# A change to a kernel

A Trainium2 kernel in raw Bass for eight cores. Each change is traced through the code before it is run; then its result is given, and at the end why.

## The inputs

From the reference program:

~~~python
kernel_name = 'mk_sandwich_d1_jaxref_r8_7ac624'
~~~

The reference program's inputs, by name, type and shape, before any split over the cores:

~~~text
L0_attn_hidden_states: float32 [4, 256, 512]
L0_attn_Wq: float32 [4096, 512]
L0_attn_Wk_down: float32 [256, 512]
L0_attn_Wv_down: float32 [256, 512]
L0_attn_Wk_up: float32 [1024, 256]
L0_attn_Wv_up: float32 [1024, 256]
L0_attn_Wo: float32 [512, 4096]
L0_ffn_gate_w: float32 [16, 512]
L0_ffn_w_gate_up: float32 [16, 256, 512]
L0_ffn_w_down: float32 [16, 512, 128]
L0_ffn_shared_w_gate_up: float32 [1024, 512]
L0_ffn_shared_w_down: float32 [512, 512]
~~~

## The kernel

This version passes the check below.

~~~python
from contextlib import ExitStack
import concourse.bass as bass
from concourse import mybir
ALU = mybir.AluOpType
ACT = mybir.ActivationFunctionType
AX_X = mybir.AxisListType.X
F32 = mybir.dt.float32
F32R = mybir.dt.float32r
P = 128
EPS = 1e-5
MASKED = -1e30
N_CORES = 8
B, S, HID = 4, 256, 512
OWN, BLOCK = 128, 64
CH = HID // P
NG, HPG, D = 8, 4, 128
LAT = 64
UPC = 2
KT = S // P
EARLY, LATE = slice(0, P), slice(P, P + S)
NE, INTER, SHARED = 16, 128, 512
N_SHARED_PAIRS = SHARED // INTER // 2
PAIRS = N_SHARED_PAIRS + NE // 2
QUARTER = 512
RAW_SLOTS, CUT_SLOTS = 6, 5
PROJECTED = [((), ())] * 2 + [((i,), (i,)) for i in range(NG - 4)] + [((NG - 4,), (NG - 4, NG - 3)), ((NG - 2,), (NG - 2,))]
def weight_stream():
    stream = [("q", 0), ("lat", 0), ("q", 1), ("k", 0), ("v", 0)]
    for i in range(NG):
        stream += [("o", j) for j in PROJECTED[i][0] + PROJECTED[i][1]]
        if i + 2 < NG:
            stream.append(("q", i + 2))
    stream += [("o", NG - 1), ("gu", 0)]
    for u in range(PAIRS):
        if u + 1 < PAIRS:
            stream.append(("gu", u + 1))
        if u >= 1:
            stream.append(("dn", u - 1))
    stream.append(("dn", PAIRS - 1))
    return list(dict.fromkeys(stream))
STREAM = weight_stream()
AT = {what: c for c, what in enumerate(STREAM)}
def quarters(c):
    return 2 if STREAM[c][0] == "dn" else 4
BY_QUARTERS = 2
def piece_quarters(c):
    return 1 if c < BY_QUARTERS else 2
WHOLE = ("k", "v")
CUT = [c for c, (what, _) in enumerate(STREAM) if what not in WHOLE]
RING_AT = {c: n for n, c in enumerate(CUT)}
PIECES = [(c, q) for c in CUT for q in range(0, quarters(c), piece_quarters(c))]
PIECE_AT = {(c, q + j): n for n, (c, q) in enumerate(PIECES) for j in range(piece_quarters(c))}
def pieces_to(what):
    return sum(c <= AT[what] for c, _ in PIECES)
TO_CUT = [("q", i + 3) for i in range(NG - 3)] + [("o", NG - 3), ("o", NG - 1), ("gu", 0)]
FFN_TO_CUT = [("gu", 3)] + [("dn", u) for u in range(1, PAIRS - 2)] + [("dn", PAIRS - 1)] * 2
WARM_START, WARM_FIRST, WARM_MIDDLE = 9, 15, 23
def build_program(nc, x, mask_in, w_q, w_lat, w_k, w_v, w_o, w_gate, w_gu, w_dn, out):
    dram = {"q": w_q, "o": w_o, "gu": w_gu, "dn": w_dn, "lat": w_lat, "k": w_k, "v": w_v}
    with ExitStack() as top:
        def sem(name):
            return top.enter_context(nc.semaphore(name))
        stages = []
        def allocators(stack):
            stages.append(stack)
            def tensor(name, shape, dt=F32):
                return stack.enter_context(nc.sbuf_tensor(name, shape, dt))
            return tensor, lambda name, shape: (tensor(f"{name}_hi", shape, F32R), tensor(f"{name}_lo", shape, F32R))
        def free():
            stages.pop().close()
        def fp(t):
            return t.bitcast(F32)
        psS = top.enter_context(nc.psum_tensor("psS", [P, 2, 512], F32))
        psT = top.enter_context(nc.psum_tensor("psT", [P, 2, 512], F32))
        psO = top.enter_context(nc.psum_tensor("psO", [P, 512], F32))
        psQ = top.enter_context(nc.psum_tensor("psQ", [P, 512], F32))
        psX = top.enter_context(nc.psum_tensor("psX", [P, 512], F32))
        psW = top.enter_context(nc.psum_tensor("psW", [P, 512], F32))
        bank_x = [psT[:, 0, :], psT[:, 1, :]]
        bank_lat = [psS[:, 0, :], psS[:, 1, :], psO[:], psW[:]]
        bank_k = [psT[:, 0, :], psT[:, 1, :]]
        bank_v = [psO[:], psW[:], psW[:], psW[:]]
        bank_gu = [psS[:, 0, :], psS[:, 1, :]]
        bank_hid = [psT[:, 0, 0:2 * OWN], psT[:, 1, 0:2 * OWN]]
        bank_y = psO[:]
        bank_x1 = [psX[:, 0:2 * P], psQ[:, 0:2 * P]]
        bank_logits = psW[:, 0:NE]
        sb, cut_pair = allocators(top)
        raw = [sb(f"raw{i}", [P, 4 * QUARTER]) for i in range(RAW_SLOTS)]
        cut_hi, cut_lo = zip(*[cut_pair(f"cut{i}", [P, 4 * QUARTER]) for i in range(CUT_SLOTS)])
        ident = sb("ident", [P, P])
        neg_half = sb("neg_half", [P, 1])
        waiter = sb("waiter", [P, 2])
        mask = sb("mask", [P, P + S])
        x_own, xn_own = sb("x_own", [P, HID]), sb("xn_own", [P, HID])
        xT_hi, xT_lo = cut_pair("xT", [P, CH, S])
        bn = sb("bn", [P, 5, 6])
        mean_var = sb("mean_var", [P, 5, 2])
        veps = sb("veps", [P, 5])
        rstd = sb("rstd", [P, 5])
        shift = sb("shift", [P, 2])
        q_sb = sb("q_sb", [P, HPG * D])
        q_turned = sb("q_turned", [P, 2, HPG, BLOCK])
        smax, nmax = sb("smax", [P, 4]), sb("nmax", [P, 4])
        rsum, rinv = sb("rsum", [P, 4]), sb("rinv", [P, 4])
        w_g = sb("w_g", [P, CH, NE])
        rank = sb("rank", [P, NE])
        gate_p, left, first, second = (sb(n, [P, NE]) for n in ("gate_p", "left", "first", "second"))
        comb = sb("comb", [P, NE])
        top1, top2, low_rank = (sb(n, [P, 1]) for n in ("top1", "top2", "low_rank"))
        tmax, tsum, tinv = (sb(n, [P, 1]) for n in ("tmax", "tsum", "tinv"))
        sb, cut_pair = allocators(ExitStack())
        lat = sb("lat", [P, 2, 2 * UPC, S])[:, :, 0:UPC, :]
        x_other, xn_other = sb("x_other", [P, HID]), sb("xn_other", [P, HID])
        free()
        sb, cut_pair = allocators(ExitStack())
        o_cut = {slot: cut_pair(f"o{slot}", [P, HPG, OWN]) for slot in (1, 2, 0)}
        o_hi, o_lo = zip(*[o_cut[slot] for slot in range(3)])
        pT = sb("pT", [P, 3 * 2 * P])
        probs = sb("probs", [P, 2, P + S])
        k_t = sb("k_t", [P, NG, S])
        v_t = sb("v_t", [P, KT, NG * D])
        free()
        sb, cut_pair = allocators(ExitStack())
        x1 = sb("x1", [P, HID])
        x1T = sb("x1T", [P, CH, OWN])
        y_mid = sb("y_mid", [P, HID])
        silu = sb("silu", [P, 2, 2 * INTER])
        hid = sb("hid", [P, 2, 2 * INTER])
        hid_hi, hid_lo = cut_pair("hid", [P, 2, 2 * OWN])
        free()
        x_in, xn = (x_own, x_other), (xn_own, xn_other)
        x_landed = [sem(f"x_landed{i}") for i in range(2)]
        mask_landed = sem("mask_landed")
        gate_landed = sem("gate_landed")
        first_landed = [[sem(f"first_landed{c}_{q}") for q in range(4)] for c in range(BY_QUARTERS)]
        raw_landed = [sem(f"raw_landed{i}") for i in range(RAW_SLOTS)]
        out_stored = sem("out_stored")
        const_step, consts_ready = sem("const_step"), sem("consts_ready")
        hi_done, cut_done = sem("hi_done"), sem("cut_done")
        stat_step, veps_done, rstd_done = sem("stat_step"), sem("veps_done"), sem("rstd_done")
        normed = sem("normed")
        turn_mm, xT_hi_done, xT_lo_done = sem("turn_mm"), sem("xT_hi_done"), sem("xT_lo_done")
        lat_mm, lat_even_done, lat_odd_done = sem("lat_mm"), sem("lat_even_done"), sem("lat_odd_done")
        k_mm, k_done = sem("k_mm"), sem("k_done")
        v_mm, v_done = sem("v_mm"), sem("v_done")
        q_mm, q_sb_done, qT_mm = sem("q_mm"), sem("q_sb_done"), sem("qT_mm")
        q_done = sem("q_done")
        score_mm, score_max, nmax_done = sem("score_mm"), sem("score_max"), sem("nmax_done")
        exp_done, rinv_done, prob_done = sem("exp_done"), sem("rinv_done"), sem("prob_done")
        pT_mm, pT_done = sem("pT_mm"), sem("pT_done")
        o_mm, o_hi_done, o_lo_done = sem("o_mm"), sem("o_hi_done"), sem("o_lo_done")
        w_mm = sem("w_mm")
        x1_added, x1_shifted = sem("x1_added"), sem("x1_shifted")
        x1T_done, router_mm, router_exp, router_step = sem("x1T_done"), sem("router_mm"), sem("router_exp"), sem("router_step")
        gu_mm, silu_done, hid_done = sem("gu_mm"), sem("silu_done"), sem("hid_done")
        hT_mm, hid_hi_done, hid_lo_done = sem("hT_mm"), sem("hid_hi_done"), sem("hid_lo_done")
        d_mm = sem("d_mm")
        y_centred, y_added = sem("y_centred"), sem("y_added")
        def landed(c, q):
            if c < len(first_landed):
                return first_landed[c][q], 16
            slot = c % RAW_SLOTS
            return raw_landed[slot], 16 * (c // RAW_SLOTS + (slot >= len(first_landed)))
        def used_up(c):
            what, i = STREAM[c]
            return {"q": (q_mm, i + 1), "lat": (lat_mm, 4), "k": (k_mm, NG), "v": (v_mm, 4), "o": (w_mm, i + 1),
                    "gu": (gu_mm, i + 1), "dn": (d_mm, i + 1)}[what]
        def is_cut(c, q):
            return cut_done, PIECE_AT[c, q] + 1
        def raw_piece(c, q):
            return raw[c % RAW_SLOTS][:, q * QUARTER:(q + piece_quarters(c)) * QUARTER]
        def cut_piece(slots, c, q):
            return slots[RING_AT[c] % CUT_SLOTS][:, q * QUARTER:(q + piece_quarters(c)) * QUARTER]
        def lat_view(bank, e):
            return bank[LAT * e:LAT * e + LAT, 0:S].rearrange("p (t a c r) -> p r a c t", a=2, c=UPC, r=2)
        X0, X1, A, R, Y = range(5)
        STAT_STEPS = 2
        block = top.enter_context(nc.Block())
        @block.sync
        def _(sp):
            def chunk(c):
                before = c - RAW_SLOTS
                if before >= 0 and STREAM[before][0] in WHOLE:
                    sp.wait_ge(*used_up(before))
                elif before >= 0:
                    sp.wait_ge(cut_done, sum(k <= before for k, _ in PIECES))
                what, i = STREAM[c]
                cols = quarters(c) * QUARTER
                slot = c % RAW_SLOTS
                sp.dma_start(raw[slot][:, 0:cols], dram[what][i]).then_inc(raw_landed[slot], 16)
            sp.dma_start(x_in[0][:], x[0:P]).then_inc(x_landed[0], 16)
            for c in range(len(first_landed)):
                for q in range(4):
                    at = slice(q * QUARTER, (q + 1) * QUARTER)
                    sp.dma_start(raw[c][:, at], dram[STREAM[c][0]][0][:, at]).then_inc(first_landed[c][q], 16)
                    if c == 0 and q == 0:
                        sp.dma_start(x_in[1][:], x[P:2 * P]).then_inc(x_landed[1], 16)
            for c in range(len(first_landed), len(STREAM)):
                chunk(c)
                if c == AT["k", 0]:
                    sp.dma_start(mask[:], mask_in).then_inc(mask_landed, 16)
                if c == RAW_SLOTS:
                    sp.dma_start(w_g[:], w_gate.rearrange("p (c e) -> p c e", c=CH)).then_inc(gate_landed, 16)
            sp.wait_ge(y_added, 1)
            sp.dma_start(out[:, 0:HID // 2], xn[0][:, 0:HID // 2]).then_inc(out_stored, 16)
            sp.wait_ge(out_stored, 32)
        @block.gpsimd
        def _(pool):
            nc.gpsimd.memset(ident[:], 0.0).then_inc(const_step, 1)
            nc.gpsimd.memset(neg_half[:], -0.5).then_inc(const_step, 1)
            pool.wait_ge(const_step, 2)
            nc.gpsimd.affine_select(out=ident[:], in_=ident[:], compare_op=ALU.not_equal, fill=1.0, base=0,
                                    pattern=[[-1, P]], channel_multiplier=1).then_inc(consts_ready, 1)
            def deviation(row):
                pool.wait_ge(veps_done, row + 1)
                nc.gpsimd.tensor_tensor(rstd[:, row:row + 1], veps[:, row:row + 1], neg_half[:],
                                        ALU.pow).then_inc(rstd_done, 1)
            for row in (X0, X1, A, R, Y):
                deviation(row)
        @block.tensor
        def _(pe):
            def three(dst, hi_l, lo_l, hi_r, lo_r, start, stop):
                nc.tensor.matmul(dst, hi_l, hi_r, start=start, stop=False)
                nc.tensor.matmul(dst, hi_l, lo_r, start=False, stop=False)
                return nc.tensor.matmul(dst, lo_l, hi_r, start=False, stop=stop)
            def three_each(dst, pairs, low_ready, start, stop):
                for n, (hi_l, _, (hi_r, lo_r)) in enumerate(pairs):
                    nc.tensor.matmul(dst, hi_l, hi_r, start=start and n == 0, stop=False)
                    nc.tensor.matmul(dst, hi_l, lo_r, start=False, stop=False)
                pe.wait_ge(*low_ready)
                for n, (_, lo_l, (hi_r, _)) in enumerate(pairs):
                    mm = nc.tensor.matmul(dst, lo_l, hi_r, start=False, stop=stop and n == len(pairs) - 1)
                return mm
            def weights(c, cols):
                pe.wait_ge(*is_cut(c, cols.start // QUARTER))
                slot = RING_AT[c] % CUT_SLOTS
                return cut_hi[slot][:, cols], cut_lo[slot][:, cols]
            def whole(c, cols):
                pe.wait_ge(*landed(c, 0))
                return raw[c % RAW_SLOTS][:, cols]
            def keep_warm(n):
                for _ in range(n):
                    nc.tensor.matmul(psX[:, 0:P], ident[:], ident[:], start=True, stop=True)
            def turn_x(t):
                for c in range(CH):
                    if t == 0 and c % 2 == 0:
                        pe.wait_ge(normed, 1 + c // 2)
                    if t == 1 and c == 0:
                        pe.wait_ge(normed, 3)
                    mm = nc.tensor.transpose(bank_x[t][:, c * P:(c + 1) * P], xn[t][:, c * P:(c + 1) * P], ident[:])
                mm.then_inc(turn_mm, 1)
            def queries(g, chs=range(CH)):
                if g:
                    pe.wait_ge(q_sb_done, g)
                if g in (2, 3):
                    pe.wait_ge(k_done, 2 * g + 2)
                pe.wait_ge(xT_hi_done, 1)
                for c in chs:
                    term = (xT_hi[:, c, 0:OWN], xT_lo[:, c, 0:OWN],
                            weights(AT["q", g], slice(c * QUARTER, (c + 1) * QUARTER)))
                    mm = three_each(psQ[:], [term], (xT_lo_done, 1), c == 0, c == CH - 1)
                    if c == CH - 1:
                        mm.then_inc(q_mm, 1)
            def turn_queries(g):
                pe.wait_ge(q_sb_done, g + 1)
                if g:
                    pe.wait_ge(q_done, g)
                for h in range(HPG):
                    mm = nc.tensor.transpose(psX[:, h * P:(h + 1) * P], q_sb[:, h * D:(h + 1) * D], ident[:])
                mm.then_inc(qT_mm, 1)
            def latents():
                pe.wait_ge(xT_lo_done, 2)
                for c, j in [(c, j) for js in ((0, 1), (2, 3)) for c in range(CH) for j in js]:
                    hi, lo = weights(AT["lat", 0], slice(c * QUARTER + j * P, c * QUARTER + (j + 1) * P))
                    mm = three(bank_lat[j][:, 0:S], hi, lo, xT_hi[:, c, :], xT_lo[:, c, :], c == 0, c == CH - 1)
                    if c == CH - 1:
                        mm.then_inc(lat_mm, 1)
            def latents_ready():
                pe.wait_ge(lat_even_done, 8)
                pe.wait_ge(lat_odd_done, 8)
            def keys(g, bank):
                for c in range(UPC):
                    at = c * NG * D + g * D
                    mm = nc.tensor.matmul(bank, whole(AT["k", 0], slice(at, at + D)), lat[:, 0, c, :],
                                          start=c == 0, stop=c == UPC - 1)
                mm.then_inc(k_mm, 1)
            def early_keys(g):
                latents_ready()
                if g >= 2:
                    pe.wait_ge(k_done, g - 1)
                keys(g, bank_k[g % 2][:, 0:S])
            def late_keys(g):
                pe.wait_ge(q_sb_done, g // 2)
                for j in range(2):
                    keys(g + j, psQ[:, j * S:(j + 1) * S])
            def values(n):
                t, half = n % 2, n // 2
                if n >= 2:
                    pe.wait_ge(v_done, n)
                for c in range(UPC):
                    at = c * NG * D + half * QUARTER
                    mm = nc.tensor.matmul(bank_v[n], lat[:, 1, c, t * P:(t + 1) * P],
                                          whole(AT["v", 0], slice(at, at + QUARTER)), start=c == 0, stop=c == UPC - 1)
                mm.then_inc(v_mm, 1)
            def scores(g):
                pe.wait_ge(q_done, g + 1)
                pe.wait_ge(k_done, g + 1)
                if g:
                    pe.wait_ge(score_max, 4 * g)
                for pair in range(2):
                    heads = slice(2 * pair, 2 * pair + 2)
                    nc.tensor.matmul(psS[:, pair, EARLY], q_turned[:, 0, heads, :], k_t[:, g, 0:P], start=True, stop=True)
                    nc.tensor.matmul(psS[:, pair, LATE], q_turned[:, 1, heads, :], k_t[:, g, :], start=True,
                                     stop=True).then_inc(score_mm, 1)
            def turn_probs(g):
                pe.wait_ge(prob_done, 4 * g + 4)
                if g:
                    pe.wait_ge(pT_done, g)
                else:
                    pe.wait_ge(k_done, 4)
                for pair in range(2):
                    to = pair * P
                    nc.tensor.transpose(psT[:, 0, to:to + P], probs[:, pair, 0:P], ident[:])
                    nc.tensor.transpose(psT[:, 0, 2 * P + to:3 * P + to], probs[:, pair, P:2 * P], ident[:])
                    mm = nc.tensor.transpose(psT[:, 1, to:to + P], probs[:, pair, 2 * P:3 * P], ident[:])
                mm.then_inc(pT_mm, 1)
            def attend(g):
                pe.wait_ge(pT_done, g + 1)
                if g:
                    pe.wait_ge(o_lo_done, g)
                if g % 4 == 0:
                    pe.wait_ge(v_done, 2 * (g // 4) + 2)
                at = slice(g * D, (g + 1) * D)
                nc.tensor.matmul(psO[:], v_t[:, 0, at], pT[:, 0:4 * P], start=True, stop=False)
                nc.tensor.matmul(psO[:, 2 * P:4 * P], v_t[:, 1, at], pT[:, 4 * P:6 * P], start=False,
                                 stop=True).then_inc(o_mm, 1)
            def project(g, heads):
                pe.wait_ge(o_hi_done, g + 1)
                if g == 0:
                    pe.wait_ge(v_done, 4)
                mm = three_each(psW[:], [(o_hi[g % 3][:, h, :], o_lo[g % 3][:, h, :],
                                          weights(AT["o", g], slice(h * QUARTER, (h + 1) * QUARTER))) for h in heads],
                                (o_lo_done, g + 1), g == 0 and 0 in heads, g == NG - 1 and HPG - 1 in heads)
                if HPG - 1 in heads:
                    mm.then_inc(w_mm, 1)
            pe.wait_ge(consts_ready, 1)
            keep_warm(WARM_START)
            turn_x(0)
            keep_warm(WARM_FIRST)
            queries(0, (0, 1))
            turn_x(1)
            queries(0, (2, 3))
            latents()
            turn_queries(0)
            queries(1)
            early_keys(0)
            scores(0)
            early_keys(1)
            early_keys(2)
            values(0)
            early_keys(3)
            values(1)
            turn_queries(1)
            for i in range(NG):
                before, behind = PROJECTED[i]
                turn_probs(i)
                if i < 2:
                    late_keys(2 * i + 4)
                for g in before:
                    project(g, (0, 1))
                if i + 1 < NG:
                    scores(i + 1)
                attend(i)
                if i + 2 < NG:
                    queries(i + 2)
                if i < 2:
                    values(i + 2)
                for g in behind:
                    project(g, (2, 3) if g in before else range(HPG))
                if i + 2 < NG:
                    turn_queries(i + 2)
            project(NG - 1, range(HPG))
            keep_warm(WARM_MIDDLE)
            def turn_x1():
                for c in range(CH):
                    if c % 2 == 0:
                        pe.wait_ge(normed, 4 + c // 2)
                    mm = nc.tensor.transpose(bank_x1[c // 2][:, c % 2 * P:(c % 2 + 1) * P], xn[0][:, c * P:(c + 1) * P],
                                             ident[:])
                    if c % 2:
                        mm.then_inc(turn_mm, 1)
            def gate_up(u, chs):
                pe.wait_ge(xT_hi_done, 3 + chs[-1] // 2)
                if u >= 2:
                    pe.wait_ge(hid_done, u - 1)
                for cs in (chs,) if u == 0 else [(c,) for c in chs]:
                    terms = [(xT_hi[:, c, 0:OWN], xT_lo[:, c, 0:OWN],
                              weights(AT["gu", u], slice(c * QUARTER, (c + 1) * QUARTER))) for c in cs]
                    mm = three_each(bank_gu[u % 2], terms, (xT_lo_done, 3 + cs[-1] // 2), 0 in cs, CH - 1 in cs)
                if CH - 1 in chs:
                    mm.then_inc(gu_mm, 1)
            def logits():
                pe.wait_ge(x1T_done, 2)
                pe.wait_ge(gate_landed, 16)
                for c in range(CH):
                    mm = nc.tensor.matmul(bank_logits, x1T[:, c, :], w_g[:, c, :], start=c == 0, stop=c == CH - 1)
                mm.then_inc(router_mm, 1)
            def turn_hidden(u):
                pe.wait_ge(hid_done, u + 1)
                if u >= 2:
                    pe.wait_ge(hid_lo_done, u - 1)
                for j in range(2):
                    mm = nc.tensor.transpose(bank_hid[u % 2][:, j * OWN:(j + 1) * OWN],
                                             hid[:, u % 2, j * INTER:(j + 1) * INTER], ident[:])
                mm.then_inc(hT_mm, 1)
            def down(u):
                pe.wait_ge(hid_hi_done, u + 1)
                ats = [slice(j * OWN, (j + 1) * OWN) for j in range(2)]
                for js in ((0, 1),) if u == PAIRS - 1 else ((0,), (1,)):
                    terms = [(hid_hi[:, u % 2, ats[j]], hid_lo[:, u % 2, ats[j]],
                              weights(AT["dn", u], slice(j * QUARTER, (j + 1) * QUARTER))) for j in js]
                    mm = three_each(bank_y, terms, (hid_lo_done, u + 1), u == 0 and 0 in js, u == PAIRS - 1 and 1 in js)
                mm.then_inc(d_mm, 1)
            turn_x1()
            gate_up(0, (0, 1))
            logits()
            gate_up(0, (2, 3))
            for u in range(PAIRS):
                if u + 1 < PAIRS:
                    gate_up(u + 1, range(CH))
                turn_hidden(u)
                if u >= 1:
                    down(u - 1)
            down(PAIRS - 1)
        @block.vector
        def _(dve):
            n_cut, n_stat = [0], [0]
            def cut(n):
                for c, q in PIECES[n_cut[0]:n_cut[0] + n]:
                    n_cut[0] += 1
                    dve.wait_ge(hi_done, n_cut[0])
                    nc.vector.tensor_tensor(cut_piece(cut_lo, c, q), raw_piece(c, q), fp(cut_piece(cut_hi, c, q)),
                                            ALU.subtract).then_inc(cut_done, 1)
            def stats(row, src):
                nc.vector.bn_stats(bn[:, row, :], src).then_inc(stat_step, 1)
                n_stat[0] += STAT_STEPS
                dve.wait_ge(stat_step, n_stat[0] - 1)
                nc.vector.bn_aggr(mean_var[:, row, :], bn[:, row, :]).then_inc(stat_step, 1)
                dve.wait_ge(stat_step, n_stat[0])
                nc.vector.tensor_scalar(veps[:, row:row + 1], mean_var[:, row, 1:2], EPS, None,
                                        ALU.add).then_inc(veps_done, 1)
            def normalise(dst, src, row, parts):
                dve.wait_ge(rstd_done, row + 1)
                for part in range(parts):
                    at = slice(part * HID // parts, (part + 1) * HID // parts)
                    nc.vector.tensor_scalar(dst[:, at], src[:, at], mean_var[:, row, 0:1], rstd[:, row:row + 1],
                                            ALU.subtract, ALU.mult).then_inc(normed, 1)
            def low(done_hi, count, dst, src, hi, done, by=1):
                dve.wait_ge(done_hi, count)
                nc.vector.tensor_tensor(dst, src, fp(hi), ALU.subtract).then_inc(done, by)
            def xT_low(t):
                at = slice(t * P, (t + 1) * P)
                low(xT_hi_done, t + 1, xT_lo[:, :, at], bank_x[t].rearrange("p (c q) -> p c q", c=CH),
                    xT_hi[:, :, at], xT_lo_done)
            def odd_latents(j):
                dve.wait_ge(lat_mm, j + 1)
                src, head = lat_view(bank_lat[j], 1), 2 * j + 1
                for r in range(2):
                    nc.vector.tensor_copy(lat[LAT * r:LAT * r + LAT, :, :, head * 32:head * 32 + 32],
                                          src[:, r]).then_inc(lat_odd_done, 1)
            def o_low(g):
                low(o_hi_done, g + 1, o_lo[g % 3][:].rearrange("p h (e q) -> p h e q", e=2),
                    psO[:].rearrange("p (e h q) -> p h e q", e=2, h=HPG),
                    o_hi[g % 3][:].rearrange("p h (e q) -> p h e q", e=2), o_lo_done)
            def row_max(g):
                for pair in range(2):
                    dve.wait_ge(score_mm, 2 * g + pair + 1)
                    nc.vector.memset(waiter[:, pair:pair + 1], 0.0)
                    for k, cols in enumerate((EARLY, LATE)):
                        i = 2 * pair + k
                        nc.vector.tensor_tensor_reduce(
                            out=probs[:, pair, cols], in0=psS[:, pair, cols], in1=mask[:, cols], scale=float(D) ** -0.5,
                            scalar=-3e38, op0=ALU.add, op1=ALU.max, accum_out=smax[:, i:i + 1]).then_inc(score_max, 1)
                dve.wait_ge(score_max, 4 * g + 4)
                nc.vector.tensor_scalar(nmax[:], smax[:], -1.0, None, ALU.mult).then_inc(nmax_done, 1)
            def normalise_probs(g):
                dve.wait_ge(exp_done, 4 * g + 4)
                nc.vector.reciprocal(rinv[:], rsum[:]).then_inc(rinv_done, 1)
                dve.wait_ge(rinv_done, g + 1)
                for i in range(4):
                    p = probs[:, i // 2, (EARLY, LATE)[i % 2]]
                    nc.vector.tensor_scalar(p, p, rinv[:, i:i + 1], None, ALU.mult).then_inc(prob_done, 1)
            for e in range(NE):
                nc.vector.memset(rank[:, e:e + 1], float(NE - e)).then_inc(router_step, 1)
            dve.wait_ge(x_landed[0], 16)
            stats(X0, x_in[0][:])
            normalise(xn[0], x_in[0], X0, 2)
            xT_low(0)
            cut(1)
            dve.wait_ge(x_landed[1], 16)
            stats(X1, x_in[1][:])
            cut(1)
            normalise(xn[1], x_in[1], X1, 1)
            cut(2)
            xT_low(1)
            cut(pieces_to(("lat", 0)) - n_cut[0])
            odd_latents(0)
            odd_latents(1)
            cut(pieces_to(("q", 1)) - n_cut[0])
            odd_latents(2)
            odd_latents(3)
            dve.wait_ge(mask_landed, 16)
            row_max(0)
            normalise_probs(0)
            cut(1)
            cut(1)
            for i in range(NG):
                todo = pieces_to(TO_CUT[i]) - n_cut[0]
                if i + 1 < NG:
                    row_max(i + 1)
                cut(min(2, todo))
                if i + 1 < NG:
                    normalise_probs(i + 1)
                o_low(i)
                cut(todo - min(2, todo))
            cut(2)
            n_router = [NE]
            def then(ins):
                n_router[0] += 1
                ins.then_inc(router_step, 1)
                dve.wait_ge(router_step, n_router[0])
            dve.wait_ge(w_mm, NG)
            stats(A, psW[:])
            dve.wait_ge(rstd_done, A + 1)
            nc.vector.scalar_tensor_tensor(out=x1[:], in0=psW[:], scalar=rstd[:, A:A + 1], in1=x_in[0][:],
                                           op0=ALU.mult, op1=ALU.add).then_inc(x1_added, 1)
            dve.wait_ge(x1_added, 1)
            stats(R, x1[:])
            nc.vector.scalar_tensor_tensor(out=shift[:, 0:1], in0=mean_var[:, A, 0:1], scalar=-1.0,
                                           in1=rstd[:, A:A + 1], op0=ALU.mult, op1=ALU.mult).then_inc(x1_added, 1)
            normalise(xn[0], x1, R, 2)
            cut(1)
            for half in range(2):
                cs = slice(2 * half, 2 * half + 2)
                low(xT_hi_done, 3 + half, xT_lo[:, cs, 0:OWN],
                    bank_x1[half].rearrange("p (c q) -> p c q", c=2), xT_hi[:, cs, 0:OWN], xT_lo_done)
            cut(2)
            def route():
                dve.wait_ge(router_mm, 1)
                then(nc.vector.tensor_reduce(tmax[:], bank_logits, AX_X, ALU.max))
                then(nc.vector.tensor_scalar(gate_p[:], bank_logits, tmax[:], None, ALU.subtract))
                dve.wait_ge(router_exp, 1)
                then(nc.vector.tensor_reduce(tsum[:], gate_p[:], AX_X, ALU.add))
                then(nc.vector.reciprocal(tinv[:], tsum[:]))
                then(nc.vector.tensor_scalar(gate_p[:], gate_p[:], tinv[:], None, ALU.mult))
            def choose(best, chosen, among):
                then(nc.vector.tensor_reduce(best[:], among[:], AX_X, ALU.max))
                then(nc.vector.scalar_tensor_tensor(out=chosen[:], in0=among[:], scalar=best[:], in1=rank[:],
                                                    op0=ALU.is_equal, op1=ALU.mult))
                then(nc.vector.tensor_reduce(low_rank[:], chosen[:], AX_X, ALU.max))
                then(nc.vector.tensor_scalar(chosen[:], rank[:], low_rank[:], None, ALU.is_equal))
            def combine():
                then(nc.vector.tensor_tensor(tsum[:], top1[:], top2[:], ALU.add))
                then(nc.vector.reciprocal(tinv[:], tsum[:]))
                then(nc.vector.tensor_tensor(first[:], first[:], second[:], ALU.add))
                then(nc.vector.scalar_tensor_tensor(out=comb[:], in0=first[:], scalar=tinv[:], in1=gate_p[:],
                                                    op0=ALU.mult, op1=ALU.mult))
            def hidden(u):
                dve.wait_ge(silu_done, u + 1)
                if u >= 2:
                    dve.wait_ge(hT_mm, u - 1)
                gate_up = bank_gu[u % 2]
                if u < N_SHARED_PAIRS:
                    nc.vector.tensor_tensor(hid[:, u % 2, :], silu[:, u % 2, :], gate_up[:, 2 * INTER:4 * INTER],
                                            ALU.mult).then_inc(hid_done, 1)
                    return
                for j in range(2):
                    e = 2 * (u - N_SHARED_PAIRS) + j
                    at = slice(j * INTER, (j + 1) * INTER)
                    last = nc.vector.scalar_tensor_tensor(
                        out=hid[:, u % 2, at], in0=silu[:, u % 2, at], scalar=comb[:, e:e + 1],
                        in1=gate_up[:, (2 + j) * INTER:(3 + j) * INTER], op0=ALU.mult, op1=ALU.mult)
                last.then_inc(hid_done, 1)
            def hidden_low(u):
                low(hid_hi_done, u + 1, hid_lo[:, u % 2, :], bank_hid[u % 2], hid_hi[:, u % 2, :], hid_lo_done)
            route()
            dve.wait_ge(x1_added, 2)
            nc.vector.tensor_scalar(x1[:], x1[:], shift[:, 0:1], None, ALU.add).then_inc(x1_shifted, 1)
            for u in range(PAIRS):
                todo = pieces_to(FFN_TO_CUT[u]) - n_cut[0]
                if u < PAIRS - 1:
                    hidden(u)
                ahead = todo if u >= PAIRS - 2 else (todo + 1) // 2
                cut(ahead)
                if u == PAIRS - 2:
                    hidden(u + 1)
                if u == 0:
                    choose(top1, first, gate_p)
                hidden_low(u)
                if u == N_SHARED_PAIRS - 1:
                    then(nc.vector.scalar_tensor_tensor(out=left[:], in0=first[:], scalar=-2.0, in1=gate_p[:],
                                                        op0=ALU.mult, op1=ALU.add))
                    choose(top2, second, left)
                    combine()
                    todo = ahead
                cut(todo - ahead)
            dve.wait_ge(d_mm, PAIRS)
            dve.wait_ge(x1_shifted, 1)
            stats(Y, bank_y)
            nc.vector.tensor_scalar(y_mid[:], bank_y, mean_var[:, Y, 0:1], None, ALU.subtract).then_inc(y_centred, 1)
            dve.wait_ge(y_centred, 1)
            dve.wait_ge(rstd_done, Y + 1)
            for half in range(2):
                at = slice(half * HID // 2, (half + 1) * HID // 2)
                nc.vector.scalar_tensor_tensor(out=xn[0][:, at], in0=y_mid[:, at], scalar=rstd[:, Y:Y + 1], in1=x1[:, at],
                                               op0=ALU.mult, op1=ALU.add).then_inc(y_added, 1)
        @block.scalar
        def _(act):
            n_cut = [0]
            def copy(dst, src):
                return nc.scalar.activation(dst, src, ACT.Copy)
            def cut(n):
                for c, q in PIECES[n_cut[0]:n_cut[0] + n]:
                    n_cut[0] += 1
                    act.wait_ge(*landed(c, q))
                    if RING_AT[c] >= CUT_SLOTS:
                        act.wait_ge(*used_up(CUT[RING_AT[c] - CUT_SLOTS]))
                    copy(cut_piece(cut_hi, c, q), raw_piece(c, q)).then_inc(hi_done, 1)
            def high(mm, count, dst, src, done):
                act.wait_ge(mm, count)
                copy(dst, src).then_inc(done, 1)
            def xT_high(t):
                high(turn_mm, t + 1, xT_hi[:, :, t * P:(t + 1) * P], bank_x[t].rearrange("p (c q) -> p c q", c=CH),
                     xT_hi_done)
            def even_latents(j):
                act.wait_ge(lat_mm, j + 1)
                src, head = lat_view(bank_lat[j], 0), 2 * j
                for r in range(2):
                    copy(lat[LAT * r:LAT * r + LAT, :, :, head * 32:head * 32 + 32], src[:, r]).then_inc(lat_even_done, 1)
            def k_out(g):
                act.wait_ge(k_mm, g + 1)
                copy(k_t[:, g, :], bank_k[g % 2][:, 0:S]).then_inc(k_done, 1)
            def late_k_out(g):
                act.wait_ge(k_mm, g + 2)
                two = psQ[:].rearrange("p (g k) -> p g k", g=2)
                copy(k_t[:, g:g + 2, :], two).then_inc(k_done, 2)
            def v_out(n):
                high(v_mm, n + 1, v_t[:, n % 2, n // 2 * QUARTER:(n // 2 + 1) * QUARTER], bank_v[n], v_done)
            def q_out(g):
                if g:
                    act.wait_ge(qT_mm, g)
                high(q_mm, g + 1, q_sb[:], psQ[:], q_sb_done)
            def q_turn_out(g):
                act.wait_ge(qT_mm, g + 1)
                if g:
                    act.wait_ge(score_mm, 2 * g)
                copy(q_turned[:], psX[:].rearrange("p (h e q) -> p e h q", h=HPG, e=2)).then_inc(q_done, 1)
            def exponentials(g):
                act.wait_ge(nmax_done, g + 1)
                for i in range(4):
                    p = probs[:, i // 2, (EARLY, LATE)[i % 2]]
                    nc.scalar.activation(p, p, ACT.Exp, bias=nmax[:, i:i + 1],
                                         accum_out=rsum[:, i:i + 1]).then_inc(exp_done, 1)
            def pT_out(g):
                high(pT_mm, g + 1, pT[:], psT[:].rearrange("p a b -> p (a b)")[:, 0:6 * P], pT_done)
            def o_high(g):
                if g >= 3:
                    act.wait_ge(w_mm, g - 2)
                high(o_mm, g + 1, o_hi[g % 3][:].rearrange("p h (e q) -> p h e q", e=2),
                     psO[:].rearrange("p (e h q) -> p h e q", e=2, h=HPG), o_hi_done)
            xT_high(0)
            cut(4)
            xT_high(1)
            cut(pieces_to(("lat", 0)) - n_cut[0])
            q_out(0)
            even_latents(0)
            even_latents(1)
            cut(pieces_to(("q", 1)) - n_cut[0])
            even_latents(2)
            even_latents(3)
            q_turn_out(0)
            q_out(1)
            k_out(0)
            k_out(1)
            exponentials(0)
            k_out(2)
            v_out(0)
            k_out(3)
            cut(1)
            v_out(1)
            q_turn_out(1)
            cut(1)
            for i in range(NG):
                todo = pieces_to(TO_CUT[i]) - n_cut[0]
                pT_out(i)
                if i < 2:
                    late_k_out(2 * i + 4)
                cut(min(2, todo))
                if i + 1 < NG:
                    exponentials(i + 1)
                o_high(i)
                if i + 2 < NG:
                    q_out(i + 2)
                if i < 2:
                    v_out(i + 2)
                cut(todo - min(2, todo))
                if i + 2 < NG:
                    q_turn_out(i + 2)
            cut(4)
            def silu_gate(u):
                act.wait_ge(gu_mm, u + 1)
                if u >= 2:
                    act.wait_ge(hid_done, u - 1)
                nc.scalar.activation(silu[:, u % 2, :], bank_gu[u % 2][:, 0:2 * INTER], ACT.Silu).then_inc(silu_done, 1)
            def hidden_high(u):
                high(hT_mm, u + 1, hid_hi[:, u % 2, :], bank_hid[u % 2], hid_hi_done)
            cut(2)
            for half in range(2):
                high(turn_mm, 3 + half, xT_hi[:, 2 * half:2 * half + 2, 0:OWN],
                     bank_x1[half].rearrange("p (c q) -> p c q", c=2), xT_hi_done)
            for half in range(2):
                high(xT_lo_done, 3 + half, x1T[:, 2 * half:2 * half + 2, :],
                     bank_x1[half].rearrange("p (c q) -> p c q", c=2), x1T_done)
            act.wait_ge(router_step, NE + 2)
            nc.scalar.activation(gate_p[:], gate_p[:], ACT.Exp).then_inc(router_exp, 1)
            for u in range(PAIRS):
                todo = pieces_to(FFN_TO_CUT[u]) - n_cut[0]
                if u < PAIRS - 1:
                    silu_gate(u)
                ahead = todo if u >= PAIRS - 2 else (todo + 1) // 2
                cut(ahead)
                if u == PAIRS - 2:
                    silu_gate(u + 1)
                hidden_high(u)
                cut(todo - ahead)
            act.wait_ge(y_added, 2)
            act.dma_start(out[:, HID // 2:], xn[0][:, HID // 2:]).then_inc(out_stored, 16)
def owned_blocks(half):
    return (0, 3, 1, 2) if half == 0 else (1, 2, 0, 3)
def causal_mask(half):
    import numpy as np
    tokens = np.concatenate([np.arange(b * BLOCK, (b + 1) * BLOCK) for b in owned_blocks(half)])
    octets = tokens[::8] // 8
    key_at = (np.arange(NG)[:, None] * (S // 8) + octets[None, :]).reshape(S)
    early = np.where(key_at[None, 0:P] <= tokens[0:BLOCK, None], 0.0, MASKED)
    late = np.where(key_at[None, :] <= tokens[BLOCK:OWN, None], 0.0, MASKED)
    one = np.concatenate([early, late], axis=1)
    return np.concatenate([one, one], axis=0).astype(np.float32)
def kernel(L0_attn_hidden_states, L0_attn_Wq, L0_attn_Wk_down, L0_attn_Wv_down, L0_attn_Wk_up, L0_attn_Wv_up,
           L0_attn_Wo, L0_ffn_gate_w, L0_ffn_w_gate_up, L0_ffn_w_down, L0_ffn_shared_w_gate_up,
           L0_ffn_shared_w_down):
    import numpy as np
    import concourse.bacc as bacc
    from concourse.bass_utils import run_bass_kernel_spmd
    c = np.ascontiguousarray
    x = np.asarray(L0_attn_hidden_states)
    w_q = np.asarray(L0_attn_Wq).reshape(NG, HPG * D, CH, P).transpose(0, 3, 2, 1).reshape(NG, P, CH * HPG * D)
    w_o = np.asarray(L0_attn_Wo).reshape(HID, NG, HPG, D).transpose(1, 3, 2, 0).reshape(NG, P, HPG * HID)
    down_k = np.asarray(L0_attn_Wk_down).reshape(NG, LAT // 2, HID)
    down_v = np.asarray(L0_attn_Wv_down).reshape(NG, LAT // 2, HID)
    w_lat = np.concatenate([down_k, down_v], axis=1).reshape(NG * LAT, CH, P).transpose(2, 1, 0).reshape(1, P, CH * HID)
    w_k, w_v = (np.asarray(w).reshape(NG * D, UPC, P).transpose(2, 1, 0).reshape(1, P, UPC * NG * D)
                for w in (L0_attn_Wk_up, L0_attn_Wv_up))
    shared = np.asarray(L0_ffn_shared_w_gate_up).reshape(2, 2 * N_SHARED_PAIRS, INTER, HID).transpose(1, 0, 2, 3)
    routed = np.asarray(L0_ffn_w_gate_up).reshape(NE, 2, INTER, HID)
    w_gu = np.concatenate([shared, routed], axis=0).reshape(PAIRS, 2, 2, INTER, CH, P)
    w_gu = w_gu.transpose(0, 5, 4, 2, 1, 3).reshape(PAIRS, P, CH * 4 * INTER)
    shared = np.asarray(L0_ffn_shared_w_down).reshape(HID, 2 * N_SHARED_PAIRS, INTER).transpose(1, 2, 0)
    routed = np.asarray(L0_ffn_w_down).transpose(0, 2, 1)
    w_dn = np.concatenate([shared, routed], axis=0).reshape(PAIRS, 2, INTER, HID)
    w_dn = w_dn.transpose(0, 2, 1, 3).reshape(PAIRS, P, 2 * HID)
    w_gate = np.asarray(L0_ffn_gate_w).reshape(NE, CH, P).transpose(2, 1, 0).reshape(P, CH * NE)
    weights = {"w_q": c(w_q), "w_lat": c(w_lat), "w_k": c(w_k), "w_v": c(w_v), "w_o": c(w_o), "w_gate": c(w_gate),
               "w_gu": c(w_gu), "w_dn": c(w_dn)}
    masks = [causal_mask(half) for half in range(2)]
    cores = []
    for core in range(N_CORES):
        batch, half = core // 2, core % 2
        rows = np.concatenate([x[batch, b * BLOCK:(b + 1) * BLOCK] for b in owned_blocks(half)], axis=0)
        cores.append({"x": c(rows), "causal": masks[half], **weights})
    nc = bacc.Bacc("TRN2", target_bir_lowering=False, num_devices=1)
    args = [nc.dram_tensor(n, a.shape, mybir.dt.from_np(a.dtype), kind="ExternalInput").ap()
            for n, a in cores[0].items()]
    args.append(nc.dram_tensor("out", (OWN, HID), F32, kind="ExternalOutput").ap())
    build_program(nc, *args)
    r = run_bass_kernel_spmd(nc, cores, core_ids=list(range(N_CORES)))
    out = np.empty((B, S, HID), np.float32)
    for core in range(N_CORES):
        batch, half = core // 2, core % 2
        for i, b in enumerate(owned_blocks(half)[:2]):
            out[batch, b * BLOCK:(b + 1) * BLOCK] = r.results[core]["out"][i * BLOCK:(i + 1) * BLOCK]
    return out
~~~

## The check

Each version is built for the chip and then run in the instruction-level simulator with its race detector on. The run must end, and the outputs must be finite and agree with the reference within bounds. A version can fail by a data race, a semaphore race, a deadlock, NaN or inf, wrong values, a read of memory that it has not written, or a refusal by the build. The simulator fills memory that was never written with NaN and refuses most reads of bytes that still belong to an earlier tile.

## Change 1, to the kernel above

~~~diff
--- before.py
+++ after.py
@@ -45,8 +45,8 @@
 BY_QUARTERS = 2
 def piece_quarters(c):
     return 1 if c < BY_QUARTERS else 2
-WHOLE = ("k", "v")
-CUT = [c for c, (what, _) in enumerate(STREAM) if what not in WHOLE]
+WHOLE = [("q", 0), ("k", 0), ("v", 0)]
+CUT = [c for c, what in enumerate(STREAM) if what not in WHOLE]
 RING_AT = {c: n for n, c in enumerate(CUT)}
 PIECES = [(c, q) for c in CUT for q in range(0, quarters(c), piece_quarters(c))]
 PIECE_AT = {(c, q + j): n for n, (c, q) in enumerate(PIECES) for j in range(piece_quarters(c))}
@@ -112,6 +112,7 @@
         sb, cut_pair = allocators(ExitStack())
         lat = sb("lat", [P, 2, 2 * UPC, S])[:, :, 0:UPC, :]
         x_other, xn_other = sb("x_other", [P, HID]), sb("xn_other", [P, HID])
+        xT = sb("xT", [P, CH, OWN])
         free()
         sb, cut_pair = allocators(ExitStack())
         o_cut = {slot: cut_pair(f"o{slot}", [P, HPG, OWN]) for slot in (1, 2, 0)}
@@ -140,7 +141,7 @@
         hi_done, cut_done = sem("hi_done"), sem("cut_done")
         stat_step, veps_done, rstd_done = sem("stat_step"), sem("veps_done"), sem("rstd_done")
         normed = sem("normed")
-        turn_mm, xT_hi_done, xT_lo_done = sem("turn_mm"), sem("xT_hi_done"), sem("xT_lo_done")
+        turn_mm, xT_done, xT_hi_done, xT_lo_done = sem("turn_mm"), sem("xT_done"), sem("xT_hi_done"), sem("xT_lo_done")
         lat_mm, lat_even_done, lat_odd_done = sem("lat_mm"), sem("lat_even_done"), sem("lat_odd_done")
         k_mm, k_done = sem("k_mm"), sem("k_done")
         v_mm, v_done = sem("v_mm"), sem("v_done")
@@ -181,7 +182,7 @@
         def _(sp):
             def chunk(c):
                 before = c - RAW_SLOTS
-                if before >= 0 and STREAM[before][0] in WHOLE:
+                if before >= 0 and STREAM[before] in WHOLE:
                     sp.wait_ge(*used_up(before))
                 elif before >= 0:
                     sp.wait_ge(cut_done, sum(k <= before for k, _ in PIECES))
@@ -237,7 +238,7 @@
                 slot = RING_AT[c] % CUT_SLOTS
                 return cut_hi[slot][:, cols], cut_lo[slot][:, cols]
             def whole(c, cols):
-                pe.wait_ge(*landed(c, 0))
+                pe.wait_ge(*landed(c, cols.start // QUARTER))
                 return raw[c % RAW_SLOTS][:, cols]
             def keep_warm(n):
                 for _ in range(n):
@@ -260,6 +261,13 @@
                     term = (xT_hi[:, c, 0:OWN], xT_lo[:, c, 0:OWN],
                             weights(AT["q", g], slice(c * QUARTER, (c + 1) * QUARTER)))
                     mm = three_each(psQ[:], [term], (xT_lo_done, 1), c == 0, c == CH - 1)
+                    if c == CH - 1:
+                        mm.then_inc(q_mm, 1)
+            def first_queries(chs):
+                pe.wait_ge(xT_done, 1)
+                for c in chs:
+                    mm = nc.tensor.matmul(psQ[:], xT[:, c, :], whole(AT["q", 0], slice(c * QUARTER, (c + 1) * QUARTER)),
+                                          start=c == 0, stop=c == CH - 1)
                     if c == CH - 1:
                         mm.then_inc(q_mm, 1)
             def turn_queries(g):
@@ -348,9 +356,9 @@
             keep_warm(WARM_START)
             turn_x(0)
             keep_warm(WARM_FIRST)
-            queries(0, (0, 1))
+            first_queries((0, 1))
             turn_x(1)
-            queries(0, (2, 3))
+            first_queries((2, 3))
             latents()
             turn_queries(0)
             queries(1)
@@ -497,12 +505,9 @@
             stats(X0, x_in[0][:])
             normalise(xn[0], x_in[0], X0, 2)
             xT_low(0)
-            cut(1)
             dve.wait_ge(x_landed[1], 16)
             stats(X1, x_in[1][:])
-            cut(1)
             normalise(xn[1], x_in[1], X1, 1)
-            cut(2)
             xT_low(1)
             cut(pieces_to(("lat", 0)) - n_cut[0])
             odd_latents(0)
@@ -669,8 +674,8 @@
                     act.wait_ge(w_mm, g - 2)
                 high(o_mm, g + 1, o_hi[g % 3][:].rearrange("p h (e q) -> p h e q", e=2),
                      psO[:].rearrange("p (e h q) -> p h e q", e=2, h=HPG), o_hi_done)
+            high(turn_mm, 1, xT[:], bank_x[0].rearrange("p (c q) -> p c q", c=CH), xT_done)
             xT_high(0)
-            cut(4)
             xT_high(1)
             cut(pieces_to(("lat", 0)) - n_cut[0])
             q_out(0)
~~~

### Trace

1. The hunks, in order.
   - `WHOLE` becomes a list of full keys and gains `("q", 0)`; `CUT`, `RING_AT`, `PIECES` and `PIECE_AT` follow from it.
   - A new SBUF tensor `xT` [128, 4, 128] F32 joins the first overlay stage.
   - A new semaphore `xT_done`.
   - `chunk` tests `STREAM[before] in WHOLE`.
   - `whole` waits on `landed(c, cols.start // QUARTER)`.
   - `first_queries` is added (psQ, `xT`, raw[0], `q_mm`).
   - The PE calls it in place of `queries(0, ...)`.
   - DVE loses `cut(1)`, `cut(1)`, `cut(2)`.
   - ACT gains a copy psT bank 0 -> `xT` and loses `cut(4)`.

2. Piece numbering. STREAM starts q0, lat, q1, k, v at c = 0..4. `CUT` formerly began 0, 1, 2, 5; now it begins 1, 2, 5. `PIECES` loses the four quarters of c = 0, so lat's pieces are 0..3 and q1's (two quarters each) are 4 and 5. Do the two cutting engines stay in step? DVE dropped 1+1+2 = 4 cuts and ACT dropped 4. `pieces_to(("lat", 0)) - n_cut[0]` is now 4 - 0, formerly 8 - 4. For q1 it is 6 - 4 = 2, formerly 10 - 8. Every later `todo` subtracts two numbers both lower by 4, and the fixed `cut(1)`, `cut(2)` and `cut(4)` act on the same chunks as before. `weights` waits for `PIECE_AT + 1`: lat quarter 0 needs cut_done 1, quarter 3 needs 4. In step.

3. Cut ring. lat takes slot 0, q1 slot 1, c = 5 slot 2. ACT waits `used_up(CUT[RING_AT[c] - CUT_SLOTS])` once the index is 5 or more. Removing the head shifts both indices by one, so a given chunk waits on the same predecessor as before. The exception is the chunk formerly at index 5, whose predecessor was q0. It now has index 4 and a slot never used before. No new wait that could close a cycle, and no lost guard.

4. Raw slot 0. Can chunk 6 overwrite q0's weights while the PE reads them? c = 6 has before = 0, and `STREAM[0]` is in `WHOLE`, so SP waits `used_up(0)` = (q_mm, 1). That increment sits on the c = 3 matmul of `first_queries`, after all four reads; the Trainium skill on TensorE states that MATMULs start and complete in program order. No cut touches raw[0] in its first life any more. Chunk 7 has before = 1 and waits cut_done 4, all of lat. Chunk 9 (before = 3, k) waits k_mm 8 and chunk 10 waits v_mm 4, since both tuples are in the list. The last chunks wait on sums that omit q0, matching the new numbering.

5. Landing waits. `first_queries` slices start at 0, 512, 1024 and 1536, giving `landed(0, 0..3)` = `first_landed[0][q]`, 16 each, one DMA per semaphore. For keys, starts reach 1024 + 7*128 = 1920, index 3, but `landed` ignores q for c >= 2. raw_landed[3] and [4] still need 16*(0+1) = 16. Later slot 0: c = 6 gives 16*(1+0) = 16, its first increment on raw_landed[0].

6. The new copy. `high(turn_mm, 1, xT[:], bank_x[0]..., xT_done)` waits for `turn_x(0)`'s last transpose, so all 512 columns of psT bank 0 exist. Source and destination are both [128, 4, 128]; ACT reads PSUM and writes SBUF, which is legal. Does DVE collide on bank 0? `xT_low(0)` waits xT_hi_done 1, which is raised by the ACT instruction after this one, and ACT is a strict FIFO. During this stretch the PE works in psX, psQ and psT bank 1. The next PE write to bank 0 is `early_keys(0)`, behind lat_even_done 8 and lat_odd_done 8, both raised on ACT and DVE after their bank-0 reads. No overlap.

7. `xT` memory. Stage one in bytes: lat 2*4*256*4 = 8192, x_other and xn_other to 12288, xT 12288..14336. Stage two: three o pairs fill 0..12288, pT 12288..15360, probs from 15360. So `xT` shares bytes with `pT`. First write of pT is `pT_out(0)` on ACT. Are the PE reads of `xT` over? ACT passed `q_out(0)`, which waits q_mm 1, long before. Stage three puts hid_lo at 12288..14336, written in the FFN, later still. Stage two totals 34816 bytes and stays the larger of these two, so the peak does not move. The tensor name `xT` differs from `xT_hi` and `xT_lo`.

8. `first_queries` operands: stationary xT[:, c, :] [128,128] F32, moving raw [128,512] F32, output one full psQ bank. Start at c = 0 only, stop at c = 3; the interposed `turn_x(1)` writes psT bank 1 and does not clear psQ's bits. K is the channel within chunk c for both sides, as in the split product. The result is out[token, head*D], the full fp32 product that the three split terms approximated. q_mm rises once, to 1; `q_out(0)` reads psQ after it.

9. Waits removed with the old path. `queries(0)` had waited xT_hi_done 1 and xT_lo_done 1. `queries(1)` still waits both, and `latents` waits xT_lo_done 2. Since xT_low(1) waits xT_hi_done 2, the high halves are covered too. psQ reuse by `queries(1)` waits q_sb_done 1. On DVE the dropped cuts carried only hi_done waits; `normalise` keeps rstd_done 2, and `stats` keeps its own stat_step waits.

10. Possible cycle at the start: PE needs xT_done 1 <- ACT <- turn_mm 1 <- normed 2 <- DVE. Then turn_x(1) needs normed 3 <- DVE normalise X1. DVE before it needs xT_hi_done 1 and the second x load, issued by SP ahead of any slot wait. ACT's xT_high(1) needs turn_mm 2, after the first two query matmuls. ACT's lat cuts need only landings, and `latents` follows. SP's chunk 6 needs q_mm 1, which depends on nothing beyond c = 0. The chain is acyclic.

11. Weighing. No fault remains from the places traced. The riskiest new access is the DMA of chunk 6 over raw[0], closed by `sp.wait_ge(*used_up(before))` at q_mm 1; next is `pT` over `xT`, closed by `q_out(0)`'s wait on q_mm. The forecast is that the version ends cleanly with right values.

Verdict before the run: it passes the check (chance of passing: 93 in 100).

### Result

The version passed the check.

## Why change 1 passed

A near version failed with a data race:

~~~text
PsumBankConflict: PSUM bank conflict (core 0): Activation READ(psT) and the earlier DVE READ(psT) both use PSUM bank 2, partitions 0-31, and nothing orders them: the earlier instruction is DVE instruction #22 and engine Activation is only synchronized with DVE instructions through #21.
Prior Instruction I-1270 : DVE TensorCopy wait:S[turn_mm]>=1 out=[dt.float32@xT_set:[[512, 128], [1, 512]]] in=[dt.float32@psT_set:[[1024, 128], [1, 512]]]  update:S[xT_done]++1
[cut]
~~~

From that version to this one:

~~~diff
--- before.py
+++ after.py
@@ -505,6 +505,4 @@
             stats(X0, x_in[0][:])
             normalise(xn[0], x_in[0], X0, 2)
-            dve.wait_ge(turn_mm, 1)
-            nc.vector.tensor_copy(xT[:], bank_x[0].rearrange("p (c q) -> p c q", c=CH)).then_inc(xT_done, 1)
             xT_low(0)
             dve.wait_ge(x_landed[1], 16)
@@ -677,4 +675,5 @@
                 high(o_mm, g + 1, o_hi[g % 3][:].rearrange("p h (e q) -> p h e q", e=2),
                      psO[:].rearrange("p (e h q) -> p h e q", e=2, h=HPG), o_hi_done)
+            high(turn_mm, 1, xT[:], bank_x[0].rearrange("p (c q) -> p c q", c=CH), xT_done)
             xT_high(0)
             xT_high(1)
~~~

The easiest place to break is the shared read of psT bank 0. The transposes of `turn_x(0)` leave it to three readers: the new copy into `xT`, `xT_high(0)` and `xT_low(0)`. In this version the first two are both on ACT, which the Trainium skill states is strict FIFO. DVE's `xT_low(0)` waits `xT_hi_done` 1, raised by `xT_high(0)`, the instruction after the copy. So the engines never read the bank together.

The near version put the copy on DVE behind only `dve.wait_ge(turn_mm, 1)`. ACT's `xT_high(0)` also waited only for `turn_mm` 1, so nothing ordered the two reads. The message names the DVE TensorCopy I-1270, DVE instruction #22. Counting agrees: 16 `rank` memsets, 3 in `stats` and 2 in `normalise` make 21, and ACT is synchronised through #21 by way of `normed` and `turn_mm`. The ACT instruction is not printed; it is likely `xT_high(0)`.

The deciding rule is in the message and the skill: two engines on one PSUM bank and quadrant collide, reads against reads included.

Raw slot 0 is kept by `STREAM[before] in WHOLE`, giving the `q_mm` 1 wait, and `pT` over `xT` by `q_out(0)`'s wait.

On a chip. No chip run of this version is shown, and a pass in the simulator leaves that open.

The trace in hindsight. The forecast was right, and step 6 decided it: it asked whether DVE collides on bank 0 and closed that with the `xT_hi_done` 1 wait and ACT's FIFO order.

One false step, 10: `q_mm` 1 "depends on nothing beyond c = 0". `turn_x(1)` stands before `first_queries((2, 3))` on the PE and waits `normed` 3, which needs the second x load. That load is issued before chunk 6, so the chain stays acyclic.

The recounts hold: cuts 4 and 4, pieces 4 and 5 for q1, `cut_done` 4, `xT` at 12288..14336, stage two 34816 bytes. The pass settles, in the simulator, the doubts on raw slot 0, the `pT` overlay and the start-up cycle.

To carry over. When a change adds a reader of a PSUM bank, check it against readers on other engines as well as writers: two reads of one bank and quadrant released by the same matmul count need their own order, by one engine's queue or by a semaphore.
